# A change to a kernel

A Trainium2 kernel in raw Bass. Each change is traced through the code before it is run; then its result is given, and at the end why.

## The inputs

From the reference program:

~~~python
kernel_name = 'mk_adaln_attn_ffn_d1_seqx_r4_e64c4a'
~~~

The reference program's inputs, by name, type and shape:

~~~text
x: float32 [4, 512, 512]
fside_BxSxS_0: float32 [4, 512, 512]
cond_512: float32 [4, 128]
L0_cond_w: float32 [512]
L0_cond_u: float32 [512]
L0_attn_W_in: float32 [512, 512]
L0_attn_b_in: float32 [512]
L0_attn_W_decay: float32 [512, 512]
L0_attn_b_decay: float32 [512]
L0_attn_W_gate: float32 [512, 512]
L0_attn_b_gate: float32 [512]
L0_attn_W_out: float32 [512, 512]
L0_attn_b_out: float32 [512]
L0_attn_decay_bias: float32 [512]
L0_cond2_w: float32 [512]
L0_cond2_u: float32 [512]
L0_ffn_Wg: float32 [512, 8]
L0_ffn_w1: float32 [8, 512, 2048]
L0_ffn_w2: float32 [8, 2048, 512]
~~~

## The kernel

This version passes the check below.

~~~python
from contextlib import ExitStack
import math
import concourse.bass as bass
from concourse import mybir
F32 = mybir.dt.float32
F32R = mybir.dt.float32r
BF16 = mybir.dt.bfloat16
I32 = mybir.dt.int32
U32 = mybir.dt.uint32
ALU = mybir.AluOpType
ACT = mybir.ActivationFunctionType
AX = mybir.AxisListType
P = 128
B, T, C = 4, 512, 512
CT = C // P
TT = T // P
NE, DFF, TOPK = 8, 2048, 2
CAP = math.ceil(1.25 * B * T * TOPK / NE)
ST = CAP // P
ROW = C + NE + 1
NO_TOKEN = 1 << 20
CAPV, DEN_MIN = 30.0, 1e-8
FT = DFF // P
FC = 4
NC = FT // FC
PIECES = 2 * FC
W1C, W2C, U1C, U2C, BIN, BGATE, BOUT, BDEC, DBIAS = range(9)
GATE_TILES = [(0, e) for e in range(CT)] + [(m, e) for e in range(CT) for m in (1, 2)]
IN_PSUM = 2
Z_COPIES = len(GATE_TILES) - IN_PSUM
def first_batch(b):
    return isinstance(b, int) and b == 0
def at_least(b, n):
    return not isinstance(b, int) or b >= n
class Steps:
    def __init__(self, eng, sem, base):
        self.eng, self.sem, self.base, self.n = eng, sem, base, 0
    def mark(self, ins):
        ins.then_inc(self.sem, 1)
        self.n += 1
    def wait(self):
        self.eng.wait_ge(self.sem, self.base + self.n)
    def do(self, ins):
        self.mark(ins)
        self.wait()
def build_program(nc, x, fside, cond, w1c, u1c, W_in, b_in, W_decay, b_decay, W_gate, b_gate,
                  W_out, b_out, decay_bias, w2c, u2c, Wg, w1, w2, out):
    slots = nc.dram_tensor("slots", ((NE + 1) * CAP, ROW), F32, kind="Internal").ap()
    out_rows = out.rearrange("b t c -> (b t) c")
    with ExitStack() as ctx:
        def sb(name, shape, dt=F32):
            return ctx.enter_context(nc.sbuf_tensor(name, shape, dt))
        ident = sb("ident", [P, P])
        counts = sb("counts", [P, NE], I32)
        rows = sb("rows", [P, ST, ROW])
        with ExitStack() as conditionings:
            cond_buffers = [conditionings.enter_context(nc.sbuf_tensor(name, [P, 4, T], F32))
                            for name in ("scaled", "k_and_exp_k", "euk", "eukv", "sums_even", "sums_odd")]
        place0 = [sb(name, [P, FC, C], F32 if name[0] == "r" else F32R)
                  for name in ("raw1_0", "raw2_0", "w1h_0", "w1l_0", "w2h_0", "w2l_0")]
        load_sems = [ctx.enter_context(nc.semaphore(name)) for name in (
            "weights_in_even", "weights_in_odd", "rows_in", "weights_high", "weights_low")]
        with ExitStack() as phase:
            conditioning_and_routing(nc, phase, ident, counts, rows, cond_buffers, place0, load_sems, slots, out_rows, x, fside, cond, w1c, u1c,
                                     W_in, b_in, W_decay, b_decay, W_gate, b_gate, W_out, b_out,
                                     decay_bias, w2c, u2c, Wg, w1, w2)
        with ExitStack() as phase:
            experts(nc, phase, ident, counts, rows, place0, load_sems, slots, out_rows, w1, w2)
def load_chunk(sp, sems, raw1, raw2, w1, w2, e, c):
    sp.dma_start(raw1, w1[bass.ds(e, 1), :, c * FC * P:(c + 1) * FC * P].rearrange("o (t p) f -> p (o t) f", p=P)).then_inc(sems[c % 2], 16)
    sp.dma_start(raw2, w2[bass.ds(e, 1), c * FC * P:(c + 1) * FC * P, :].rearrange("o (t p) n -> p (o t) n", p=P)).then_inc(sems[c % 2], 16)
def load_slot_rows(sp, sem, rows, slots, e):
    sp.dma_start(rows[:], slots[bass.ds(e * CAP, CAP)].rearrange("(i p) c -> p i c", p=P)).then_inc(sem, 16)
def pieces(place):
    raw1, raw2, w1h, w1l, w2h, w2l = place
    return ([(raw1[:, n], w1h[:, n], w1l[:, n]) for n in range(CT)] +
            [(raw2[:, n], w2h[:, n], w2l[:, n]) for n in range(FC)])
def weight_high(nc, piece, s_wh):
    raw, high, _ = piece
    nc.scalar.activation(high, raw, ACT.Copy).then_inc(s_wh, 1)
def weight_low(nc, piece, s_wl):
    raw, high, low = piece
    nc.vector.tensor_tensor(low, raw, high.bitcast(F32), ALU.subtract).then_inc(s_wl, 1)
def conditioning_and_routing(nc, ctx, ident, counts, rows, cond_buffers, place0, load_sems, slots, out_rows, x, fside, cond, w1c, u1c,
                             W_in, b_in, W_decay, b_decay, W_gate, b_gate, W_out, b_out,
                             decay_bias, w2c, u2c, Wg, w1, w2):
    def sb(name, shape, dt=F32):
        return ctx.enter_context(nc.sbuf_tensor(name, shape, dt))
    def ps(name, shape, dt=F32):
        return ctx.enter_context(nc.psum_tensor(name, shape, dt))
    def sem(name):
        return ctx.enter_context(nc.semaphore(name))
    lower = sb("lower", [P, P], BF16)
    ones = sb("ones", [P, P], BF16)
    expert_no = sb("expert_no", [P, TT, NE])
    slot_base = sb("slot_base", [P, TT, NE])
    token_no = sb("token_no", [P, B * TT], U32)
    vec = sb("vec", [P, 9, CT])
    wm = sb("wm", [P, 4, CT, C])
    wg = sb("wg", [P, CT, NE])
    tf = sb("tf", [P, B])
    half_tf = sb("half_tf", [P, B])
    neg_scale = sb("neg_scale", [P, B])
    ew = sb("ew", [P, 2, CT])
    decay = sb("decay", [P, B * 2 * CT])
    one_m = sb("one_m", [P, B * 2 * CT])
    one_md2 = sb("one_md2", [P, B * 2 * CT])
    bdec = sb("bdec", [P, CT])
    x_rows = rows[:, 0:TT, 0:C]
    f_rows = sb("f_rows", [P, TT, C])
    xT = sb("xT", [P, 2, CT, T])
    kT = cond_buffers[1][:, 0:2]
    ek = cond_buffers[1][:, 2:4]
    ekv = sb("ekv", [P, 2, T])
    euk, eukv = (cond_buffers[n][:].rearrange("p (r c) t -> p r c t", r=2) for n in (2, 3))
    sums = [cond_buffers[n][:].rearrange("p (c n) t -> p c n t", c=2) for n in (4, 5)]
    scaled = cond_buffers[0][:].rearrange("p (c n) t -> p c n t", c=2)
    recip0 = sb("recip0", [P, 2, T])
    r1T = sb("r1T", [P, 2, CT, T])
    ratio2 = sb("ratio2", [P, 2, CT, T])
    sig = sb("sig", [P, CT, T])
    z_in = sb("z_in", [P, CT, T])
    z_dec = sb("z_dec", [P, CT, T])
    z_gate = sb("z_gate", [P, CT, T])
    x2_rows = sb("x2_rows", [P, TT, C])
    r2_rows = sb("r2_rows", [P, TT, ROW])
    logit = sb("logit", [P, TT, NE])
    top = sb("top", [P, TT, NE])
    top_i = sb("top_i", [P, TT, NE], U32)
    top_f = sb("top_f", [P, TT, NE])
    oh = sb("oh", [P, 2, TT, NE])
    sel = sb("sel", [P, TT, NE], BF16)
    carry = sb("carry", [P, NE], BF16)
    sel_sum = sb("sel_sum", [P, NE])
    pe_ = sb("prob", [P, TT, NE])
    psum_ = sb("prob_sum", [P, TT])
    slot_f = sb("slot_f", [P, TT, NE])
    slot_t = sb("slot_t", [P, TT, NE])
    dest_f = sb("dest_f", [P, 2, TT])
    dest = sb("dest", [P, 2, TT], U32)
    ps_f = ps("ps_f", [P, T])
    ps_x = ps("ps_x", [P, T])
    ps_mm = ps("ps_mm", [P, 3, T])
    bank = lambda e: ps_x[:] if e == 1 else ps_mm[:, (0, None, 1, 2)[e], :]
    ps_to = ps("ps_to", [P, C])
    ps_small = ps("ps_small", [P, 512])
    ps_logit = ps_small[:, 0:32].rearrange("p (i e) -> p i e", i=TT)
    ps_pos = ps_small[:, 32:64].rearrange("p (i e) -> p i e", i=TT)
    ps_count = ps_small[:, 64:72]
    ps_decay = ps("ps_decay", [P, 512])[:, 0:B * 2 * CT]
    s_vec, s_w, s_f_in, s_x_in = sem("vec_in"), sem("w_in"), sem("f_in"), sem("x_in")
    s_init, s_x2_out, s_x2_free, s_disp = sem("slots_init"), sem("x2_out"), sem("x2_rows_free"), sem("dispatched")
    s_pool_setup, s_template, s_consts = sem("pool_setup"), sem("template"), sem("consts_ready")
    s_setup_v, s_setup_a = sem("setup_dve"), sem("setup_act")
    s_f_tp, s_x_tp, s_k, s_xT = sem("f_transposed"), sem("x_transposed"), sem("k_ready"), sem("xT_ready")
    s_caps, s_ek, s_euk, s_ekv, s_eukv = sem("caps_ready"), sem("ek_ready"), sem("euk_ready"), sem("ekv_ready"), sem("eukv_ready")
    s_bwd, s_scaled, s_den, s_ln, s_rec, s_newton, s_ratio = (
        sem("bwd_done"), sem("scaled_ready"), sem("den_ready"), sem("ln_ready"), sem("recip_ready"),
        sem("newton_ready"), sem("ratio_ready"))
    s_fold, s_vt = sem("fold_steps"), sem("vectors_transposed")
    s_sig1, s_r1, s_mm, s_z, s_gates = sem("sig1_ready"), sem("r1_ready"), sem("mm_done"), sem("z_ready"), sem("gates_ready")
    s_rec_steps, s_y, s_wo, s_x2, s_sig2, s_r2 = (
        sem("recurrence_steps"), sem("y_ready"), sem("wout_done"), sem("x2_ready"), sem("sig2_ready"), sem("r2_ready"))
    s_to, s_ev_x2, s_ev_r2, s_logit = sem("rows_transposed"), sem("x2_rows_ready"), sem("r2_rows_ready"), sem("logits_done")
    s_route, s_shift, s_pexp, s_sel, s_pos, s_dest, s_count = (
        sem("route_steps"), sem("shift_ready"), sem("prob_exp"), sem("sel_ready"), sem("pos_done"), sem("dest_ready"), sem("count_done"))
    N_V = 9
    N_VEC = N_V + 1
    ROUTE_STEPS = 17 + 2 * TT
    vec_cond = z_gate[:, 0, :]
    vec_rows = z_gate[0:N_V * CT, 1, 0:P]
    block = ctx.enter_context(nc.Block())
    def col(b, c, ct):
        return bass.ds(b * (2 * CT) + (c * CT + ct), 1)
    @block.sync
    def _(sp):
        def load_f(b):
            sp.dma_start(f_rows[:], fside[bass.ds(b, 1)].rearrange("o (i p) c -> p (o i) c", p=P)).then_inc(s_f_in, 16)
        def load_x(b):
            sp.dma_start(x_rows, x[bass.ds(b, 1)].rearrange("o (i p) c -> p (o i) c", p=P)).then_inc(s_x_in, 16)
        def store(b):
            sp.wait_ge(s_ev_x2, TT * (b + 1))
            sp.dma_start(out_rows[bass.ds(b * T, T)].rearrange("(i p) c -> p i c", p=P), x2_rows[:]).then_inc(s_x2_out, 16)
            sp.wait_ge(s_x2_out, 16 * (b + 1))
            sp.sem_inc(s_x2_free, 1)
        def load_w(n):
            sp.dma_start(wm[:, n], (W_in, W_decay, W_gate, W_out)[n].rearrange("(t p) n -> p t n", p=P)).then_inc(s_w, 16)
        def clear_slots(first, last):
            for e in range(first, last):
                sp.dma_start(slots[e * CAP:(e + 1) * CAP, :].rearrange("(p i) c -> p i c", i=ST),
                             r2_rows[:, 0:1, :].to_broadcast([P, ST, ROW])).then_inc(s_init, 16)
        sp.sem_inc(s_x2_free, 1)
        sp.dma_start(vec_cond[:], cond.rearrange("b d -> (b d)").partition_broadcast(P)).then_inc(s_vec, 16)
        for n, vector in ((W1C, w1c), (W2C, w2c), (U1C, u1c), (U2C, u2c), (BIN, b_in), (BGATE, b_gate),
                          (BOUT, b_out), (BDEC, b_decay), (DBIAS, decay_bias)):
            sp.dma_start(vec_rows[n * CT:(n + 1) * CT, :], vector.rearrange("(t p) -> t p", p=P)).then_inc(s_vec, 16)
        load_f(0)
        load_x(0)
        load_w(0)
        load_w(1)
        sp.wait_ge(s_f_tp, CT)
        load_f(1)
        load_w(2)
        load_w(3)
        sp.dma_start(wg[:], Wg.rearrange("(t p) e -> p t e", p=P)).then_inc(s_w, 16)
        sp.wait_ge(s_x_tp, CT)
        load_x(1)
        sp.wait_ge(s_template, 2)
        clear_slots(1, NE // 2)
        for b in range(2, B):
            sp.wait_ge(s_f_tp, b * CT)
            load_f(b)
            sp.wait_ge(s_x_tp, b * CT)
            load_x(b)
            if b == 2:
                clear_slots(NE // 2, NE + 1)
        store(0)
        sp.wait_ge(s_f_tp, B * CT)
        load_f(B - 1)
        store(1)
        sp.wait_ge(s_ratio, B * CT)
        sp.wait_ge(s_eukv, B * CT + 1)
        load_chunk(sp, load_sems, place0[0][:], place0[1][:], w1, w2, 0, 0)
        with sp.Fori(2, B) as b:
            store(b)
        sp.wait_ge(s_x_tp, B * CT)
        sp.wait_ge(s_disp, 16 * (1 + TT * TOPK * B))
        load_slot_rows(sp, load_sems[2], rows, slots, 0)
        sp.wait_ge(s_f_in, 16 * (B + 1))
        sp.wait_ge(s_x2_out, 16 * B)
        sp.wait_ge(s_init, 16 * NE)
    @block.gpsimd
    def _(pool):
        g = nc.gpsimd
        setup = Steps(pool, s_pool_setup, 0)
        setup.mark(g.memset(ident[:], 0.0))
        setup.mark(g.memset(lower[:], 1.0))
        setup.do(g.memset(ones[:], 1.0))
        setup.mark(g.affine_select(out=ident[:], in_=ident[:], compare_op=ALU.not_equal, fill=1.0, base=0,
                                   pattern=[[-1, P]], channel_multiplier=1))
        setup.mark(g.affine_select(out=lower[:], in_=lower[:], compare_op=ALU.is_gt, fill=0.0, base=0,
                                   pattern=[[1, P]], channel_multiplier=-1))
        setup.mark(g.iota(expert_no[:], [[0, TT], [1, NE]], base=0, channel_multiplier=0,
                          allow_small_or_imprecise_dtypes=True))
        setup.mark(g.iota(slot_base[:], [[0, TT], [CAP, NE]], base=0, channel_multiplier=0,
                          allow_small_or_imprecise_dtypes=True))
        setup.mark(g.iota(token_no[:], [[P, B * TT]], base=0, channel_multiplier=1))
        g.memset(carry[:], 0.0).then_inc(s_consts, 1)
        def products(u, ct):
            r = ct % 2
            pool.wait_ge(s_ek, u + 1)
            if not isinstance(u, int) or u >= 2:
                pool.wait_ge(s_den, u - 1)
            g.tensor_tensor(ekv[:, r], ek[:, r], kT[:, r], ALU.mult).then_inc(s_ekv, 1)
            pool.wait_ge(s_euk, u + 1)
            g.tensor_tensor(eukv[:, r, 0], euk[:, r, 0], kT[:, r], ALU.mult)
            g.tensor_tensor(eukv[:, r, 1], euk[:, r, 1], kT[:, r], ALU.mult).then_inc(s_eukv, 1)
        def newton(u, ct):
            r = ct % 2
            for c in range(2):
                pool.wait_ge(s_rec, 2 * u + c + 1)
                g.tensor_tensor(sums[r][:, c, 1], sums[r][:, c, 1], recip0[:, c], ALU.mult)
                g.tensor_tensor(sums[r][:, c, 0], sums[r][:, c, 0], recip0[:, c], ALU.mult).then_inc(s_newton, 1)
        def conditioning(b):
            for s in range(CT + 1):
                if s >= 1:
                    newton(b * CT + (s - 1), s - 1)
                if s < CT:
                    products(b * CT + (s + 1), (s + 1) % CT)
        def dispatch(b):
            pool.wait_ge(s_ev_r2, TT * (b + 1))
            pool.wait_ge(s_dest, b + 1)
            pool.wait_ge(s_init, 16 * NE)
            pool.wait_ge(s_disp, 16 * (1 + TT * TOPK * b))
            pool.nop(nofuse=True)
            for i in range(TT):
                for k in range(TOPK):
                    pool.indirect_dma_start(
                        out=slots, out_offset=bass.IndirectOffsetOnAxis(ap=dest[:, k, i:i + 1], axis=0),
                        in_=r2_rows[:, i, :], in_offset=None, bounds_check=NE * CAP - 1, oob_is_err=False,
                    ).then_inc(s_disp, 16)
        products(0, 0)
        pool.wait_ge(s_template, 2)
        pool.dma_start(slots[0:CAP, :].rearrange("(p i) c -> p i c", i=ST),
                       r2_rows[:, 0:1, :].to_broadcast([P, ST, ROW])).then_inc(s_disp, 16)
        conditioning(0)
        conditioning(1)
        with pool.Fori(2, B) as b:
            conditioning(b)
            dispatch(b - 2)
        dispatch(B - 2)
        dispatch(B - 1)
        pool.wait_ge(s_disp, 16 * (1 + TT * TOPK * B))
    @block.tensor
    def _(pe):
        def transpose_f(b, ct):
            u = b * CT + ct
            if ct == 0:
                pe.wait_ge(s_f_in, 16 * (b + 1))
            if not (isinstance(u, int) and u == 0):
                pe.wait_ge(s_k, u)
            for i in range(TT):
                last = nc.tensor.transpose(ps_f[:, i * P:(i + 1) * P], f_rows[:, i, ct * P:(ct + 1) * P], ident[:])
            last.then_inc(s_f_tp, 1)
        def transpose_x(b, ct):
            if ct == 0:
                pe.wait_ge(s_x_in, 16 * (b + 1))
                if at_least(b, 2):
                    pe.wait_ge(s_x2, CT * (b - 1))
            if not (first_batch(b) and ct == 0):
                pe.wait_ge(s_xT, b * CT + ct)
            for i in range(TT):
                last = nc.tensor.transpose(ps_x[:, i * P:(i + 1) * P], x_rows[:, i, ct * P:(ct + 1) * P], ident[:])
            last.then_inc(s_x_tp, 1)
        def gate(b, k):
            m, e = GATE_TILES[k]
            if k == 0:
                pe.wait_ge(s_r1, b + 1)
            if k < 3 and at_least(b, 1):
                pe.wait_ge(s_x2, CT * (b - 1) + (1, 3, 4)[k])
            if k >= 3:
                pe.wait_ge(s_z, Z_COPIES * b + k - 2)
            for dt in range(CT):
                last = nc.tensor.matmul(ps_mm[:, k % 3, :], wm[:, m, dt, e * P:(e + 1) * P],
                                        r1T[:, bass.ds(b % 2, 1), dt, :].rearrange("p o t -> p (o t)"),
                                        start=(dt == 0), stop=(dt == CT - 1))
            last.then_inc(s_mm, 1)
        def project(b, x_done):
            for dt in range(CT):
                pe.wait_ge(s_y, CT * b + dt + 1)
                for e in range(CT):
                    if dt == 0 and e == 1:
                        pe.wait_ge(s_xT, CT * x_done)
                    if dt == 0 and e == 2:
                        pe.wait_ge(s_gates, CT * (b + 1))
                    last = nc.tensor.matmul(bank(e), wm[:, 3, dt, e * P:(e + 1) * P], z_gate[:, dt, :],
                                            start=(dt == 0), stop=(dt == CT - 1))
                    if dt == CT - 1:
                        last.then_inc(s_wo, 1)
        def x2_row(b, i):
            if i == 0:
                pe.wait_ge(s_x2, CT * (b + 1))
            else:
                pe.wait_ge(s_ev_x2, TT * b + i)
            for ct in range(CT):
                last = nc.tensor.transpose(ps_to[:, ct * P:(ct + 1) * P], z_dec[:, ct, i * P:(i + 1) * P], ident[:])
            last.then_inc(s_to, 1)
        def r2_row(b, i):
            if i == 0:
                pe.wait_ge(s_r2, b + 1)
                pe.wait_ge(s_ev_x2, TT * (b + 1))
            else:
                pe.wait_ge(s_ev_r2, TT * b + i)
            for ct in range(CT):
                last = nc.tensor.transpose(ps_to[:, ct * P:(ct + 1) * P], sig[:, ct, i * P:(i + 1) * P], ident[:])
            last.then_inc(s_to, 1)
        def logits(b):
            pe.wait_ge(s_r2, b + 1)
            for i in range(TT):
                for ct in range(CT):
                    last = nc.tensor.matmul(ps_logit[:, i, :], sig[:, ct, i * P:(i + 1) * P], wg[:, ct, :],
                                            start=(ct == 0), stop=(ct == CT - 1))
            last.then_inc(s_logit, 1)
        def places(b):
            pe.wait_ge(s_sel, b + 1)
            for i in range(TT):
                nc.tensor.matmul(ps_pos[:, i, :], lower[:], sel[:, i, :], start=True, stop=False)
                for j in range(i):
                    nc.tensor.matmul(ps_pos[:, i, :], ones[:], sel[:, j, :], start=False, stop=False)
                last = nc.tensor.matmul(ps_pos[:, i, :], ones[:], carry[:], start=False, stop=True)
            last.then_inc(s_pos, 1)
        def step(b, cond, gates, tail):
            if cond:
                transpose_f(b, 1)
            if tail:
                project(b - 2, b if cond else B)
            if cond:
                transpose_f(b, 2)
            for k in range(len(GATE_TILES)):
                if gates:
                    gate(b - 1, k)
                if tail and k < TT:
                    x2_row(b - 2, k)
                if tail and k == 5:
                    logits(b - 2)
                if tail and 5 <= k <= 8:
                    r2_row(b - 2, k - 5)
                if cond and k == 2:
                    transpose_f(b, 3)
                if cond and k == 5:
                    transpose_f(b + 1, 0)
                if cond and 6 <= k <= 9:
                    transpose_x(b, k - 6)
                if tail and k == 9:
                    places(b - 2)
        pe.wait_ge(s_pool_setup, 8)
        pe.wait_ge(s_vec, 16 * N_VEC)
        nc.tensor.transpose(ps_small[:, 0:N_V * CT], vec_rows, ident[0:N_V * CT, 0:N_V * CT]).then_inc(s_vt, 1)
        pe.wait_ge(s_consts, 2)
        transpose_f(0, 0)
        step(0, True, False, False)
        pe.wait_ge(s_w, 16 * 5)
        step(1, True, True, False)
        with pe.Fori(2, B) as b:
            step(b, True, True, True)
        step(B, False, True, True)
        step(B + 1, False, False, True)
        pe.wait_ge(s_dest, B)
        nc.tensor.matmul(ps_count, ones[:], carry[:], start=True, stop=True).then_inc(s_count, 1)
    @block.scalar
    def _(act):
        a = nc.scalar
        def copy_f(b, ct):
            u = b * CT + ct
            act.wait_ge(s_f_tp, u + 1)
            if at_least(u, 2):
                act.wait_ge(s_eukv, u - 1)
            a.activation(kT[:, ct % 2], ps_f[:], ACT.Copy).then_inc(s_k, 1)
        def copy_x(b, ct):
            act.wait_ge(s_x_tp, b * CT + ct + 1)
            if ct == 0 and at_least(b, 2):
                act.wait_ge(s_x2, CT * (b - 1))
            act.nop(nofuse=True)
            a.activation(xT[:, bass.ds(b % 2, 1), ct, :], ps_x[:].rearrange("p (o t) -> p o t", o=1),
                         ACT.Copy).then_inc(s_xT, 1)
        def exps(b, ct):
            u, r = b * CT + ct, ct % 2
            act.wait_ge(s_caps, u + 1)
            a.activation(ek[:, r], ek[:, r], ACT.Exp).then_inc(s_ek, 1)
            a.activation(euk[:, r], euk[:, r], ACT.Exp).then_inc(s_euk, 1)
        def scale(b, ct):
            u, r = b * CT + ct, ct % 2
            if at_least(u, 1):
                act.wait_ge(s_den, u)
            for c in range(2):
                act.wait_ge(s_bwd, 2 * u + c + 1)
                a.activation(scaled[:, c, :, 1:T], sums[r][:, c, :, 1:T], ACT.Copy,
                             scale=one_md2[:, col(b, c, ct)]).then_inc(s_scaled, 1)
        def first_reciprocal(b, ct):
            u, r = b * CT + ct, ct % 2
            act.wait_ge(s_den, u + 1)
            if not isinstance(b, int) or u >= 1:
                act.wait_ge(s_newton, 2 * u)
            for c in range(2):
                a.activation(recip0[:, c], sums[r][:, c, 1], ACT.Ln).then_inc(s_ln, 1)
            for c in range(2):
                act.wait_ge(s_ln, 2 * u + c + 1)
                a.activation(recip0[:, c], recip0[:, c], ACT.Exp, scale=-1.0).then_inc(s_rec, 1)
        def gate_source(k):
            m, e = GATE_TILES[k]
            return (z_in, z_dec, z_gate)[m], (vec[:, BIN, e:e + 1], bdec[:, e:e + 1], vec[:, BGATE, e:e + 1])[m], e
        def gate_sum(b, k):
            if k == 0 and at_least(b, 1):
                act.wait_ge(s_wo, CT * b)
            if k == CT and at_least(b, 1):
                act.wait_ge(s_to, 2 * TT * (b - 1) + TT)
            z, bias, e = gate_source(k)
            act.wait_ge(s_mm, 12 * b + k + 1)
            a.activation(z[:, e], ps_mm[:, k % 3, :], ACT.Identity, bias=bias).then_inc(s_z, 1)
        def inputs(b):
            act.wait_ge(s_z, Z_COPIES * b + CT)
            a.activation(z_in[:], z_in[:], ACT.Silu)
        def gate_functions(b):
            act.wait_ge(s_z, Z_COPIES * (b + 1))
            for k in range(CT, len(GATE_TILES)):
                z, bias, e = gate_source(k)
                if k < Z_COPIES:
                    last = a.activation(z[:, e], z[:, e], ACT.Sigmoid)
                else:
                    act.wait_ge(s_mm, 12 * b + k + 1)
                    last = a.activation(z[:, e], ps_mm[:, k % 3, :], ACT.Sigmoid, bias=bias)
                if GATE_TILES[k][0] == 2:
                    last.then_inc(s_gates, 1)
        def sigmoid_x(b):
            act.wait_ge(s_xT, CT * (b + 1))
            if at_least(b, 1):
                act.wait_ge(s_r1, b)
            if at_least(b, 2):
                act.wait_ge(s_to, 2 * TT * (b - 1))
            act.nop(nofuse=True)
            a.activation(sig[:], xT[:, bass.ds(b % 2, 1)].rearrange("p o c t -> p (o c) t"), ACT.Sigmoid).then_inc(s_sig1, 1)
        def sigmoid_x2(b, r1_done):
            act.wait_ge(s_x2, CT * (b + 1))
            act.wait_ge(s_r1, r1_done)
            a.activation(sig[:], z_dec[:], ACT.Sigmoid).then_inc(s_sig2, 1)
        def x2_row(b, i):
            if i == 0:
                act.wait_ge(s_x2_free, b + 1)
            act.wait_ge(s_to, 2 * TT * b + i + 1)
            a.activation(x2_rows[:, i], ps_to[:], ACT.Copy).then_inc(s_ev_x2, 1)
        def r2_row(b, i):
            if i == 0:
                act.wait_ge(s_init, 16 * NE)
                act.wait_ge(s_disp, 16 * (1 + TT * TOPK * b))
            act.wait_ge(s_to, 2 * TT * b + TT + i + 1)
            a.activation(r2_rows[:, i, 0:C], ps_to[:], ACT.Copy).then_inc(s_ev_r2, 1)
        def probabilities(b):
            act.wait_ge(s_shift, b + 1)
            a.activation(pe_[:], pe_[:], ACT.Exp).then_inc(s_pexp, 1)
        def step(b, cond, gates, tail):
            def sums_of(ks):
                if gates:
                    for k in ks:
                        gate_sum(b - 1, k)
            def unit(s):
                if cond:
                    copy_f(b if s + 1 < CT else b + 1, (s + 1) % CT)
                    if s >= 1:
                        first_reciprocal(b, s - 1)
                    scale(b, s)
                    exps(b if s + 1 < CT else b + 1, (s + 1) % CT)
            if cond:
                act.preload_act_table_set("natural_log_exp_and_others")
            unit(0)
            sums_of([0])
            if tail:
                x2_row(b - 2, 0)
            unit(1)
            sums_of([1])
            if tail:
                x2_row(b - 2, 1)
                sigmoid_x2(b - 2, b if cond else B)
                act.preload_act_table_set("natural_log_exp_and_others")
            sums_of([2])
            if tail:
                x2_row(b - 2, 2)
            if gates and not cond:
                act.wait_ge(load_sems[0], 32)
                for piece in pieces(place0):
                    weight_high(nc, piece, load_sems[3])
            unit(2)
            for k in (3, 4, 5, 6):
                sums_of([k])
                if tail and k == 3:
                    x2_row(b - 2, k)
                if tail and k >= 5:
                    r2_row(b - 2, k - 5)
            if cond:
                copy_x(b, 0)
            unit(3)
            for k in (7, 8):
                sums_of([k])
                if tail:
                    r2_row(b - 2, k - 5)
                if cond:
                    copy_x(b, k - 6)
            if tail:
                probabilities(b - 2)
            if cond:
                first_reciprocal(b, CT - 1)
            if gates:
                inputs(b - 1)
            sums_of([9])
            if cond:
                copy_x(b, CT - 1)
            if gates:
                gate_functions(b - 1)
            if cond:
                sigmoid_x(b)
        act.wait_ge(s_setup_v, 1)
        setup = Steps(act, s_setup_a, 0)
        setup.do(a.activation(ew[:], vec[:, W1C:W2C + 1, :], ACT.Exp))
        setup.do(a.activation(ew[:], ew[:], ACT.Exp, scale=-1.0))
        act.wait_ge(s_setup_v, 2)
        setup.do(a.activation(tf[:], tf[:], ACT.Sigmoid))
        act.wait_ge(s_consts, 2)
        copy_f(0, 0)
        exps(0, 0)
        step(0, True, False, False)
        step(1, True, True, False)
        with act.Fori(2, B) as b:
            step(b, True, True, True)
        step(B, False, True, True)
        step(B + 1, False, False, True)
    @block.vector
    def _(dve):
        v = nc.vector
        d0 = lambda b, c, ct, n: ps_decay[:, col(b, c, ct)].to_broadcast([P, n])
        setup = Steps(dve, s_setup_v, 0)
        dve.wait_ge(s_vt, 1)
        setup.do(v.tensor_copy(vec[:].rearrange("p n t -> p (n t)"), ps_small[:, 0:N_V * CT]))
        dve.wait_ge(s_vec, 16 * N_VEC)
        setup.mark(v.tensor_reduce(tf[:], vec_cond.rearrange("p (b d) -> p b d", b=B), AX.X, ALU.add))
        setup.mark(v.tensor_tensor(bdec[:], vec[:, BDEC], vec[:, DBIAS], ALU.add))
        dve.wait_ge(s_setup_a, 3)
        setup.mark(v.tensor_scalar(half_tf[:], tf[:], 0.5, 0.5, ALU.mult, ALU.add))
        setup.mark(v.tensor_scalar(neg_scale[:], tf[:], 0.2, 0.8, ALU.mult, ALU.add))
        setup.wait()
        setup.mark(v.tensor_scalar(neg_scale[:], neg_scale[:], -1.0, None, ALU.mult))
        for b in range(B):
            setup.mark(v.tensor_scalar(decay[:, b * 2 * CT:(b + 1) * 2 * CT], ew[:].rearrange("p c t -> p (c t)"),
                                       half_tf[:, b:b + 1], None, ALU.mult))
        setup.wait()
        setup.mark(v.tensor_copy(ps_decay, decay[:]))
        setup.mark(v.tensor_scalar(one_m[:], decay[:], -1.0, 1.0, ALU.mult, ALU.add))
        setup.wait()
        v.scalar_tensor_tensor(out=one_md2[:], in0=decay[:], scalar=1.0, in1=one_m[:], op0=ALU.add,
                               op1=ALU.mult).then_inc(s_consts, 1)
        v.memset(r2_rows[:, 0], 0.0).then_inc(s_template, 1)
        dve.wait_ge(s_template, 1)
        v.memset(r2_rows[:, 0, C + NE:ROW].bitcast(U32), NO_TOKEN).then_inc(s_template, 1)
        def caps(b, ct):
            u, r = b * CT + ct, ct % 2
            dve.wait_ge(s_k, u + 1)
            if at_least(u, 2):
                dve.wait_ge(s_den, u - 1)
            v.tensor_scalar(ek[:, r], kT[:, r], CAPV, None, ALU.min)
            for c in range(2):
                last = v.tensor_scalar(euk[:, r, c], kT[:, r], vec[:, U1C + c, ct:ct + 1], CAPV, ALU.add, ALU.min)
            last.then_inc(s_caps, 1)
        def backward(b, ct):
            u, r = b * CT + ct, ct % 2
            dve.wait_ge(s_ekv, u + 1)
            if at_least(u, 2):
                dve.wait_ge(s_ratio, u - 1)
            for c in range(2):
                v.tensor_tensor_scan(sums[r][:, c, 1, ::-1], d0(b, c, ct, T), ek[:, r, ::-1], 0.0, ALU.mult, ALU.add)
                v.tensor_tensor_scan(sums[r][:, c, 0, ::-1], d0(b, c, ct, T), ekv[:, r, ::-1], 0.0, ALU.mult, ALU.add).then_inc(s_bwd, 1)
        def fold(b, ct):
            u, r = b * CT + ct, ct % 2
            steps = Steps(dve, s_fold, 6 * u)
            for c in range(2):
                dve.wait_ge(s_scaled, 2 * u + c + 1)
                for n in range(2):
                    s = sums[r][:, c, n]
                    ins = v.tensor_tensor_scan(s[:, 1:T], d0(b, c, ct, T - 1), scaled[:, c, n, 1:T], s[:, 0:1], ALU.mult, ALU.add)
                    if n == 1:
                        steps.mark(ins)
            steps.wait()
            steps.mark(v.tensor_tensor(sums[r][:, 0, 1], sums[r][:, 0, 1], euk[:, r, 0], ALU.add))
            steps.mark(v.tensor_tensor(sums[r][:, 1, 1], sums[r][:, 1, 1], euk[:, r, 1], ALU.add))
            dve.wait_ge(s_eukv, u + 1)
            steps.mark(v.tensor_tensor(sums[r][:, 0, 0], sums[r][:, 0, 0], eukv[:, r, 0], ALU.add))
            steps.do(v.tensor_tensor(sums[r][:, 1, 0], sums[r][:, 1, 0], eukv[:, r, 1], ALU.add))
            v.tensor_scalar(sums[r][:, :, 1], sums[r][:, :, 1], DEN_MIN, None, ALU.max).then_inc(s_den, 1)
        def ratio(b, ct):
            u, r = b * CT + ct, ct % 2
            for c, dst in enumerate((r1T, ratio2)):
                dve.wait_ge(s_newton, 2 * u + c + 1)
                if ct == 0 and at_least(b, 2):
                    dve.wait_ge(*((s_mm, 12 * (b - 1)) if c == 0 else (s_r2, b - 1)))
                last = v.scalar_tensor_tensor(out=dst[:, bass.ds(b % 2, 1), ct, :],
                                              in0=sums[r][:, c, 1].rearrange("p (o t) -> p o t", o=1), scalar=2.0,
                                              in1=sums[r][:, c, 0].rearrange("p (o t) -> p o t", o=1),
                                              op0=ALU.subtract, op1=ALU.mult)
            last.then_inc(s_ratio, 1)
        def first_out(b):
            dve.wait_ge(s_sig1, b + 1)
            dve.wait_ge(s_ratio, CT * (b + 1))
            r1 = r1T[:, bass.ds(b % 2, 1)].rearrange("p o c t -> p (o c) t")
            v.scalar_tensor_tensor(out=r1, in0=r1, scalar=neg_scale[:, bass.ds(b, 1)], in1=sig[:],
                                   op0=ALU.mult, op1=ALU.mult).then_inc(s_r1, 1)
        def recurrence(b):
            steps = Steps(dve, s_rec_steps, 2 * CT * b)
            for e in range(CT):
                dve.wait_ge(s_gates, CT * b + e + 1)
                steps.do(v.scalar_tensor_tensor(out=z_in[:, e], in0=z_dec[:, e], scalar=1.0, in1=z_in[:, e],
                                                op0=ALU.subtract, op1=ALU.mult))
                steps.do(v.tensor_tensor_scan(z_in[:, e], z_dec[:, e], z_in[:, e], 0.0, ALU.mult, ALU.subtract))
                v.tensor_tensor(z_gate[:, e], z_gate[:, e], z_in[:, e], ALU.mult).then_inc(s_y, 1)
        def residual(b):
            for e in range(CT):
                dve.wait_ge(s_wo, CT * b + e + 1)
                if e == 0:
                    dve.wait_ge(s_y, CT * (b + 1))
                v.scalar_tensor_tensor(out=z_dec[:, e:e + 1], in0=bank(e).rearrange("p (o t) -> p o t", o=1), scalar=vec[:, BOUT, e:e + 1],
                                       in1=xT[:, bass.ds(b % 2, 1), e, :], op0=ALU.add, op1=ALU.add).then_inc(s_x2, 1)
        def second_out(b):
            dve.wait_ge(s_sig2, b + 1)
            v.scalar_tensor_tensor(out=sig[:], in0=ratio2[:, bass.ds(b % 2, 1)].rearrange("p o c t -> p (o c) t"),
                                   scalar=neg_scale[:, bass.ds(b, 1)], in1=sig[:],
                                   op0=ALU.mult, op1=ALU.mult).then_inc(s_r2, 1)
        bc = lambda ap: ap.to_broadcast([P, TT, NE])
        def select(b, st):
            dve.wait_ge(s_logit, b + 1)
            st.do(v.tensor_copy(logit[:], ps_logit))
            dve.nop(nofuse=True)
            for i in range(TT):
                st.mark(v.max(top[:, i], logit[:, i]))
            st.wait()
            v.tensor_tensor(pe_[:], logit[:], bc(top[:, :, 0:1]), ALU.subtract).then_inc(s_shift, 1)
            for i in range(TT):
                st.mark(v.max_index(top_i[:, i], top[:, i], logit[:, i]))
            st.wait()
            st.do(v.tensor_copy(top_f[:], top_i[:]))
            for k in range(TOPK):
                st.mark(v.tensor_tensor(oh[:, k], expert_no[:], bc(top_f[:, :, k:k + 1]), ALU.is_equal))
            st.wait()
            v.tensor_tensor(sel[:], oh[:, 0], oh[:, 1], ALU.add).then_inc(s_sel, 1)
            dve.wait_ge(s_sel, b + 1)
            st.mark(v.tensor_reduce(sel_sum[:], sel[:].rearrange("p i e -> p e i"), AX.X, ALU.add))
        def place(b, st):
            dve.wait_ge(s_ev_r2, TT * (b + 1))
            st.mark(v.tensor_copy(r2_rows[:, :, C + NE:ROW].bitcast(U32),
                                  token_no[:, bass.ds(b * TT, TT)].rearrange("p (i o) -> p i o", o=1)))
            dve.wait_ge(s_pexp, b + 1)
            st.do(v.tensor_reduce(psum_[:], pe_[:], AX.X, ALU.add))
            st.do(v.reciprocal(psum_[:], psum_[:]))
            st.mark(v.tensor_tensor(r2_rows[:, :, C:C + NE], pe_[:], bc(psum_[:].rearrange("p (i o) -> p i o", o=1)), ALU.mult))
            dve.wait_ge(s_pos, b + 1)
            st.do(v.tensor_scalar(slot_t[:], ps_pos, float(CAP), float(NO_TOKEN), ALU.is_ge, ALU.mult))
            st.do(v.tensor_tensor(slot_f[:], ps_pos, slot_t[:], ALU.add))
            st.do(v.tensor_tensor(slot_f[:], slot_f[:], slot_base[:], ALU.add))
            for k in range(TOPK):
                st.do(v.tensor_tensor(slot_t[:], slot_f[:], oh[:, k], ALU.mult))
                st.do(v.tensor_reduce(dest_f[:, k], slot_t[:], AX.X, ALU.add))
            st.do(v.tensor_tensor(carry[:], carry[:], sel_sum[:], ALU.add))
            dve.wait_ge(s_disp, 16 * (1 + TT * TOPK * b))
            v.tensor_copy(dest[:], dest_f[:]).then_inc(s_dest, 1)
            assert st.n == ROUTE_STEPS, st.n
        dve.wait_ge(s_consts, 2)
        dve.wait_ge(s_pool_setup, 8)
        def step(b, cond, gates, tail):
            st = Steps(dve, s_route, ROUTE_STEPS * (b - 2)) if tail else None
            for s in range(CT):
                if cond:
                    backward(b, s)
                    caps(b if s + 1 < CT else b + 1, (s + 1) % CT)
                if tail and s == 0:
                    residual(b - 2)
                if cond:
                    fold(b, s)
                if tail and s == 1:
                    second_out(b - 2)
                if gates and not cond and s == 1:
                    for n, piece in enumerate(pieces(place0)):
                        dve.wait_ge(load_sems[3], n + 1)
                        weight_low(nc, piece, load_sems[4])
                if tail and s == 2:
                    select(b - 2, st)
                if cond and s >= 1:
                    ratio(b, s - 1)
            if cond:
                ratio(b, CT - 1)
            if gates:
                recurrence(b - 1)
            if cond:
                first_out(b)
            if tail:
                place(b - 2, st)
        caps(0, 0)
        step(0, True, False, False)
        step(1, True, True, False)
        with dve.Fori(2, B) as b:
            step(b, True, True, True)
        step(B, False, True, True)
        step(B + 1, False, False, True)
        dve.wait_ge(s_count, 1)
        v.tensor_copy(counts[:], ps_count).then_inc(s_count, 1)
        dve.wait_ge(s_count, 2)
def experts(nc, ctx, ident, counts, rows, place0, load_sems, slots, out_rows, w1, w2):
    def sb(name, shape, dt=F32):
        return ctx.enter_context(nc.sbuf_tensor(name, shape, dt))
    def ps(name, shape, dt=F32):
        return ctx.enter_context(nc.psum_tensor(name, shape, dt))
    def sem(name):
        return ctx.enter_context(nc.semaphore(name))
    place1 = [sb(name, [P, FC, C], F32 if name[0] == "r" else F32R)
              for name in ("raw1_1", "raw2_1", "w1h_1", "w1l_1", "w2h_1", "w2l_1")]
    ring = [place0, place1]
    raw1, raw2, w1h, w1l, w2h, w2l = ([place[n] for place in ring] for n in range(6))
    xh, xl = sb("xh", [P, 2, CT, CAP], F32R), sb("xl", [P, 2, CT, CAP], F32R)
    hh, hl = sb("hh", [P, 2, CAP], F32R), sb("hl", [P, 2, CAP], F32R)
    y = sb("y", [P, ST, C])
    gate = sb("gate", [P, ST])
    token = sb("token", [P, ST], U32)
    ps_y = ps("ps_y", [P, ST, C])
    ps_h = ps("ps_h", [P, 2, 512])
    ps_t = ps("ps_t", [P, CT, P])
    s_w, (s_rows, s_wh, s_wl) = load_sems[:2], load_sems[2:]
    s_tp, s_xh, s_xl = sem("rows_transposed2"), sem("x_high"), sem("x_low")
    s_h, s_hh, s_hl, s_f = sem("hidden_done"), sem("hidden_high"), sem("hidden_low"), sem("hidden_used")
    s_y, s_ya, s_yv = sem("y_done"), sem("y_even"), sem("y_odd")
    s_gate, s_token, s_add = sem("gate_ready"), sem("token_ready"), sem("rows_added")
    s_y0 = sem("y_cleared")
    SPLIT_AT = {0: range(0, 0), 1: range(0, 3), 2: range(3, 7), 3: range(7, 8)}
    TURN_AT = {3: 0, 5: 1, 7: 2, 9: 3, 11: 4}
    HALF = P // 2
    CLASSES = range(4 * HALF, CAP + 1, HALF)
    def by_class(eng, e, body):
        count = eng.value_load(counts[0:1, bass.ds(e, 1)], min_val=0, max_val=B * T)
        def choose(classes):
            if len(classes) == 1:
                body(classes[0])
                return
            middle = (len(classes) - 1) // 2
            with eng.If(count < classes[middle] + 1):
                choose(classes[:middle + 1])
            with eng.Else():
                choose(classes[middle + 1:])
        choose(CLASSES)
    def slot_tiles(n):
        return [(i, min(P, n - i * P)) for i in range(-(-n // P))]
    def hidden_parts(f, n):
        return ((0, 0, n // 2, 1), (1, n // 2, n, 1)) if n > 512 else ((f % 2, 0, n, 2),)
    def turned(e, i):
        return ps_y[:, i, :].rearrange("p (t q) -> p t q", q=P) if isinstance(e, int) else ps_t[:]
    block = ctx.enter_context(nc.Block())
    @block.sync
    def _(sp):
        def weights(e, c):
            load_chunk(sp, s_w, raw1[c % 2][:], raw2[c % 2][:], w1, w2, e, c)
        def expert(e):
            for c in range(NC):
                if not (isinstance(e, int) and c < 2):
                    sp.wait_ge(s_wl, PIECES * (e * NC + (c - 1)))
                if not (isinstance(e, int) and c == 0):
                    weights(e, c)
                if c == 1:
                    sp.wait_ge(s_tp, ST * (e + 1))
                    sp.wait_ge(s_gate, e + 1)
                    sp.wait_ge(s_token, e + 1)
                    load_slot_rows(sp, s_rows, rows, slots, e + 1)
        expert(0)
        with sp.Fori(1, NE) as e:
            expert(e)
        sp.wait_ge(s_wl, PIECES * (NE * NC - 1))
        weights(0, 0)
        sp.wait_ge(s_w[0], 32 * (NE * NC // 2 + 1))
        sp.wait_ge(s_w[1], 32 * (NE * NC // 2))
        sp.wait_ge(s_rows, 16 * (NE + 1))
    @block.gpsimd
    def _(pool):
        nc.gpsimd.memset(y[:], 0.0).then_inc(s_y0, 1)
        def expert(e, first):
            pool.wait_ge(s_rows, 16 * (e + 1))
            if not first:
                pool.wait_ge(s_add, 16 * ST * e)
            pool.nop(nofuse=True)
            nc.gpsimd.tensor_copy(token[:], rows[:, :, C + NE:ROW].bitcast(U32).rearrange("p i o -> p (i o)")).then_inc(s_token, 1)
            pool.wait_ge(s_token, e + 1)
            pool.wait_ge(s_ya, e + 2)
            pool.wait_ge(s_yv, e + 2)
            pool.wait_ge(s_y0, 1)
            pool.nop(nofuse=True)
            for i in range(ST):
                pool.indirect_dma_start(
                    out=out_rows, out_offset=bass.IndirectOffsetOnAxis(ap=token[:, i:i + 1], axis=0),
                    in_=y[:, i, :], in_offset=None, bounds_check=B * T - 1, oob_is_err=False,
                    compute_op=ALU.add).then_inc(s_add, 16)
        expert(0, True)
        with pool.Fori(1, NE) as e:
            expert(e, False)
        pool.wait_ge(s_add, 16 * ST * NE)
    @block.tensor
    def _(pe):
        def turn(e, i):
            pe.wait_ge(s_rows, 16 * (e + 1))
            if not isinstance(e, int):
                pe.wait_ge(s_xl, ST * e + i)
            for ct in range(CT):
                last = nc.tensor.transpose(turned(e, i)[:, ct, :], rows[:, i, ct * P:(ct + 1) * P], ident[:])
            last.then_inc(s_tp, 1)
        def up(e, par, f, n):
            g = e * NC + f // FC
            if f % FC == 0:
                pe.wait_ge(s_wl, PIECES * (g + 1))
            if f == 0:
                pe.wait_ge(s_xl, ST * (e + 1))
            hidden = e * FT + f
            r, j = (f // FC) % 2, f % FC
            for k, (bank, lo, hi, signals) in enumerate(hidden_parts(f, n)):
                if n > 512:
                    pe.wait_ge(s_hl, 2 * hidden + (k + 1))
                else:
                    pe.wait_ge(s_hl, 2 * hidden + (2 if f == 0 else 0))
                for dt in range(CT):
                    wcol = slice(j * P, (j + 1) * P)
                    o = ps_h[:, bank, 0:hi - lo]
                    nc.tensor.matmul(o, w1h[r][:, dt, wcol], xh[:, par, dt, lo:hi], start=(dt == 0), stop=False)
                    nc.tensor.matmul(o, w1h[r][:, dt, wcol], xl[:, par, dt, lo:hi], start=False, stop=False)
                    last = nc.tensor.matmul(o, w1l[r][:, dt, wcol], xh[:, par, dt, lo:hi], start=False, stop=(dt == CT - 1))
                last.then_inc(s_h, signals)
        def down(e, f, n):
            if f == 0:
                pe.wait_ge(s_ya, e + 1)
                pe.wait_ge(s_yv, e + 1)
            pe.wait_ge(s_hl, 2 * (e * FT + f) + 4)
            r, j = (f // FC) % 2, f % FC
            for i, m in slot_tiles(n):
                tok = slice(i * P, i * P + m)
                nc.tensor.matmul(ps_y[0:m, i, :], hh[:, f % 2, tok], w2h[r][:, j], start=(f == 0), stop=False)
                nc.tensor.matmul(ps_y[0:m, i, :], hl[:, f % 2, tok], w2h[r][:, j], start=False, stop=False)
                last = nc.tensor.matmul(ps_y[0:m, i, :], hh[:, f % 2, tok], w2l[r][:, j], start=False, stop=(f == FT - 1))
            last.then_inc(s_y if f == FT - 1 else s_f, 1)
        for i in range(ST):
            turn(0, i)
        with pe.Fori(0, NE // 2) as pair:
            for par in range(2):
                e = pair * 2 + par
                def body(n):
                    up(e, par, 0, n)
                    for f in range(FT):
                        if f + 1 < FT:
                            up(e, par, f + 1, n)
                        if f in TURN_AT:
                            turn(e + 1, TURN_AT[f])
                        down(e, f, n)
                by_class(pe, e, body)
    @block.scalar
    def _(act):
        a = nc.scalar
        def token_high(e, par, i):
            act.wait_ge(s_tp, ST * e + i + 1)
            a.activation(xh[:, par, :, i * P:(i + 1) * P], turned(e, i), ACT.Copy).then_inc(s_xh, 1)
        act.sem_inc(s_ya, 1)
        for i in range(ST):
            token_high(0, 0, i)
        with act.Fori(0, NE // 2) as pair:
            for par in range(2):
                e = pair * 2 + par
                def body(n):
                    for f in range(FT):
                        hidden = e * FT + f
                        if f >= 2:
                            act.wait_ge(s_f, e * (FT - 1) + (f - 1))
                        for k, (bank, lo, hi, signals) in enumerate(hidden_parts(f, n)):
                            act.wait_ge(s_h, 2 * hidden + (k + signals))
                            a.activation(hh[:, f % 2, lo:hi], ps_h[:, bank, 0:hi - lo], ACT.Relu).then_inc(s_hh, signals)
                        c = f // FC
                        for q in SPLIT_AT[f % FC]:
                            if q == 0 and c > 0:
                                act.wait_ge(s_f, e * (FT - 1) + c * FC)
                            if q == 0:
                                act.wait_ge(s_w[(c + 1) % 2], 32 * (e * (NC // 2) + ((c + 1) // 2 + 1)))
                            weight_high(nc, pieces(ring[(c + 1) % 2])[q], s_wh)
                        if f in TURN_AT:
                            token_high(e + 1, 1 - par, TURN_AT[f])
                    act.wait_ge(s_y, e + 1)
                    act.wait_ge(s_gate, e + 1)
                    act.wait_ge(s_y0, 1)
                    act.wait_ge(s_token, e + 1)
                    for i, m in slot_tiles(n)[0::2]:
                        last = a.activation(y[0:m, i], ps_y[0:m, i, :], ACT.Copy, scale=gate[0:m, i:i + 1])
                    last.then_inc(s_ya, 1)
                by_class(act, e, body)
    @block.vector
    def _(dve):
        v = nc.vector
        def token_low(e, par, i):
            dve.wait_ge(s_xh, ST * e + i + 1)
            s = slice(i * P, (i + 1) * P)
            v.tensor_tensor(xl[:, par, :, s], turned(e, i), xh[:, par, :, s].bitcast(F32), ALU.subtract).then_inc(s_xl, 1)
        dve.sem_inc(s_hl, 2)
        dve.sem_inc(s_yv, 1)
        for i in range(ST):
            token_low(0, 0, i)
        with dve.Fori(0, NE // 2) as pair:
            for par in range(2):
                e = pair * 2 + par
                dve.wait_ge(s_rows, 16 * (e + 1))
                dve.wait_ge(s_ya, e + 1)
                dve.wait_ge(s_yv, e + 1)
                v.tensor_copy(gate[:], rows[:, :, bass.ds(e + C, 1)].rearrange("p i o -> p (i o)")).then_inc(s_gate, 1)
                def body(n):
                    for f in range(FT):
                        for k, (bank, lo, hi, signals) in enumerate(hidden_parts(f, n)):
                            dve.wait_ge(s_hh, 2 * (e * FT + f) + (k + signals))
                            v.scalar_tensor_tensor(out=hl[:, f % 2, lo:hi], in0=ps_h[:, bank, 0:hi - lo], scalar=0.0,
                                                   in1=hh[:, f % 2, lo:hi].bitcast(F32), op0=ALU.max,
                                                   op1=ALU.subtract).then_inc(s_hl, signals)
                        c = f // FC
                        for q in SPLIT_AT[f % FC]:
                            dve.wait_ge(s_wh, PIECES * (e * NC + (c + 1)) + q + 1)
                            weight_low(nc, pieces(ring[(c + 1) % 2])[q], s_wl)
                        if f in TURN_AT:
                            token_low(e + 1, 1 - par, TURN_AT[f])
                    dve.wait_ge(s_y, e + 1)
                    dve.wait_ge(s_gate, e + 1)
                    dve.wait_ge(s_y0, 1)
                    dve.wait_ge(s_token, e + 1)
                    for i, m in slot_tiles(n)[1::2]:
                        last = v.tensor_scalar(y[0:m, i], ps_y[0:m, i, :], gate[0:m, i:i + 1], None, ALU.mult)
                    last.then_inc(s_yv, 1)
                by_class(dve, e, body)
_INS = ["x", "fside_BxSxS_0", "cond_512", "L0_cond_w", "L0_cond_u", "L0_attn_W_in", "L0_attn_b_in",
        "L0_attn_W_decay", "L0_attn_b_decay", "L0_attn_W_gate", "L0_attn_b_gate", "L0_attn_W_out",
        "L0_attn_b_out", "L0_attn_decay_bias", "L0_cond2_w", "L0_cond2_u", "L0_ffn_Wg", "L0_ffn_w1", "L0_ffn_w2"]
def kernel(**inputs):
    import numpy as _np
    import concourse.bacc as _bacc
    from concourse import mybir as _mybir
    from concourse.bass_utils import run_bass_kernel_spmd as _run
    nc = _bacc.Bacc("TRN2", target_bir_lowering=False, num_devices=1)
    arrays, args = {}, []
    for name in _INS:
        a = _np.ascontiguousarray(inputs[name])
        arrays[f"in_{name}_dram"] = a
        args.append(nc.dram_tensor(f"in_{name}_dram", a.shape, _mybir.dt.from_np(a.dtype), kind="ExternalInput").ap())
    args.append(nc.dram_tensor("out_0_dram", (B, T, C), _mybir.dt.float32, kind="ExternalOutput").ap())
    build_program(nc, *args)
    r = _run(nc, [arrays], core_ids=[0])
    return r.results[0]["out_0_dram"]
~~~

## The check

Each version is built for the chip and then run in the instruction-level simulator with its race detector on. The run must end, and the outputs must be finite and agree with the reference within bounds. A version can fail by a data race, a semaphore race, a deadlock, NaN or inf, wrong values, a read of memory that it has not written, or a refusal by the build. The simulator fills memory that was never written with NaN and refuses most reads of bytes that still belong to an earlier tile.

## Change 1, to the kernel above

~~~diff
--- before.py
+++ after.py
@@ -157,6 +157,7 @@
     s_bwd, s_scaled, s_den, s_ln, s_rec, s_newton, s_ratio = (
         sem("bwd_done"), sem("scaled_ready"), sem("den_ready"), sem("ln_ready"), sem("recip_ready"),
         sem("newton_ready"), sem("ratio_ready"))
+    s_own = sem("numerator_own_term")
     s_fold, s_vt = sem("fold_steps"), sem("vectors_transposed")
     s_sig1, s_r1, s_mm, s_z, s_gates = sem("sig1_ready"), sem("r1_ready"), sem("mm_done"), sem("z_ready"), sem("gates_ready")
     s_rec_steps, s_y, s_wo, s_x2, s_sig2, s_r2 = (
@@ -257,8 +258,12 @@
             g.tensor_tensor(eukv[:, r, 1], euk[:, r, 1], kT[:, r], ALU.mult).then_inc(s_eukv, 1)
         def newton(u, ct):
             r = ct % 2
+            pool.wait_ge(s_den, u + 1)
+            for c in range(2):
+                g.tensor_tensor(sums[r][:, c, 0], sums[r][:, c, 0], eukv[:, r, c], ALU.add).then_inc(s_own, 1)
             for c in range(2):
                 pool.wait_ge(s_rec, 2 * u + c + 1)
+                pool.wait_ge(s_own, 2 * u + c + 1)
                 g.tensor_tensor(sums[r][:, c, 1], sums[r][:, c, 1], recip0[:, c], ALU.mult)
                 g.tensor_tensor(sums[r][:, c, 0], sums[r][:, c, 0], recip0[:, c], ALU.mult).then_inc(s_newton, 1)
         def conditioning(b):
@@ -618,7 +623,7 @@
                 v.tensor_tensor_scan(sums[r][:, c, 0, ::-1], d0(b, c, ct, T), ekv[:, r, ::-1], 0.0, ALU.mult, ALU.add).then_inc(s_bwd, 1)
         def fold(b, ct):
             u, r = b * CT + ct, ct % 2
-            steps = Steps(dve, s_fold, 6 * u)
+            steps = Steps(dve, s_fold, 4 * u)
             for c in range(2):
                 dve.wait_ge(s_scaled, 2 * u + c + 1)
                 for n in range(2):
@@ -629,9 +634,7 @@
             steps.wait()
             steps.mark(v.tensor_tensor(sums[r][:, 0, 1], sums[r][:, 0, 1], euk[:, r, 0], ALU.add))
             steps.mark(v.tensor_tensor(sums[r][:, 1, 1], sums[r][:, 1, 1], euk[:, r, 1], ALU.add))
-            dve.wait_ge(s_eukv, u + 1)
-            steps.mark(v.tensor_tensor(sums[r][:, 0, 0], sums[r][:, 0, 0], eukv[:, r, 0], ALU.add))
-            steps.do(v.tensor_tensor(sums[r][:, 1, 0], sums[r][:, 1, 0], eukv[:, r, 1], ALU.add))
+            steps.wait()
             v.tensor_scalar(sums[r][:, :, 1], sums[r][:, :, 1], DEN_MIN, None, ALU.max).then_inc(s_den, 1)
         def ratio(b, ct):
             u, r = b * CT + ct, ct % 2
~~~

### Trace

1. Hunks in order.
- Hunk 1 adds semaphore `s_own`.
- Hunk 2 makes Pool's `newton` wait `s_den` ≥ u+1, add `eukv[:, r, c]` into `sums[r][:, c, 0]` twice (incrementing `s_own`), then wait `s_own` before the multiplies.
- Hunk 3 changes the `s_fold` base from 6u to 4u.
- Hunk 4 removes DVE's `wait_ge(s_eukv, u + 1)` and both numerator adds, and places `steps.wait()` before the DEN_MIN clamp.

2. Counts. `fold` marks one scan per c (2), then two `euk` adds, so 4 per unit. At u=0 the waits are 2 and 4; at u=1, 6 and 8; at u=15, 62 and 64. Base 4u matches. `s_own` rises by 2 per unit: u=0 waits 1, 2; u=8 waits 17, 18; u=15 waits 31, 32. Only Pool increments it, in order.

3. Operand legality. Both add inputs and the output are SBUF F32 of [P, T], so Pool never touches PSUM. `eukv` sits in a cond buffer with the same 512-column rows.

4. Can Pool's add overlap DVE's numerator scans? Per c, the n=0 scan precedes the marked n=1 scan. DVE waits for the marks before the clamp, whose completion raises `s_den`. Pool waits for that. The clamp writes only n=1 bytes, so the two are disjoint and ordered.

5. Who relied on the removed `s_eukv` wait? Take `euk` and `kT` first: Pool's `products(u)` reads them and unit u+2 overwrites them. `copy_f` for unit u+2 waits `s_eukv` ≥ u+1 before writing `kT`, and `caps` for u+2 waits `s_k` ≥ u+3. That chain still covers both buffers.

6. DVE's `euk` adds need ACT's exponentials. They stood before the removed wait already. `exps(u)` precedes `scale(u)` on ACT's strict FIFO and DVE waits `s_scaled`, so this remains ordered.

7. Reuse of `eukv[r]` by `products(u+2)`. Pool order is products(0), products(1), newton(0), products(2), newton(1), products(3) and so on. newton(u) waits `s_own` ≥ 2u+2 before products(u+2), so both reads have completed. The weight load that `weight_low`'s write over `eukv` follows waits `s_ratio` ≥ 16, which follows `s_newton`. Closed.

8. Now the new read of `eukv[:, r, c]` in newton(u): which wait proves products(u) complete? For u=1, newton(0) stands between, and its `s_own` wait is on a Pool instruction issued after products(1). For u=8, newton(7) lies between products(8) and newton(8). Given completion in program order these are covered.

9. For u=0 there is no earlier newton. Pool issues products(0), the template DMA, products(1), then waits `s_den` ≥ 1 and reads `eukv[:, 0, 0]`. Does `s_den`=1 imply `s_eukv`=1?
- DVE: `backward(0,0)` waits `s_ekv` ≥ 1, which is the product before the `eukv` ones. `caps(0,1)` waits `s_k` ≥ 2. `fold(0,0)` waits `s_scaled` 1, 2. The clamp follows.
- ACT: unit(0) runs `copy_f(0,1)` with u=1, so `at_least(u, 2)` gives no `s_eukv` wait; `scale(0,0)` waits `s_bwd`.
- products(1) waits `s_ek` and `s_euk` ≥ 2, both from `exps(0,1)`, whose own wait is on `s_caps`.
- None of these reaches `s_eukv`.

10. Does the later `s_rec` wait help? ACT's unit(1) runs `copy_f(0,2)`, waiting `s_eukv` ≥ 1, before `first_reciprocal(0,0)`. So `s_rec` ≥ 1 would imply it, but both new adds are issued before that wait. Previously DVE's own `s_eukv` wait fed `s_den`; that link has gone.

11. Does Pool program order suffice? The Trainium skill's GPSIMD page says completion does not hold back the next Pool instruction, and names stale reads where a different core wrote the partitions. Here each core reads its own 16 partitions, so that named hazard does not apply directly. The code still takes semaphores for same-engine read-after-write: Pool's setup waits between memset and `affine_select`, and ACT waits `s_ln` although another Ln intervenes. A detector ordering accesses by semaphores would find the u=0 read unordered.

12. Deadlock. newton(0) needs `s_den`=1, which needs only products(0)'s `ekv`. products(u≥2) needs `s_den` ≥ u−1, already met by newton(u−2). No cycle. Values keep scans, own term, then reciprocal multiply; the finite-value path is unchanged.

13. The one gap is the first unit's Pool write of `eukv` followed by a Pool read with no covering wait. It is present on every schedule as a missing edge, though three later Pool products make physical staleness unlikely. The forecast is a data race report at newton(0); a pass remains possible if same-core Pool order counts as ordering.

Verdict before the run: it fails with a data race (chance of passing: 36 in 100).

### Result

The version failed with a data race.

~~~text
RaceCondition: Single-core race (core 0)
READ(eukv) without proper synchronization with prior op WRITE(eukv) which is Pool instruction #16, but this READ is only synchronized with Pool instructions through #15.
Prior Instruction I-151 :  PL TensorTensor wait:S[euk_ready]>=1 out=[dt.float32@eukv_set:[[2048, 128], [1, 512]]] in=[dt.float32@euk_set:[[2048, 128], [1, 512]], dt.float32@k_and_exp_k_set:[[2048, 128], [1, 512]]] op=AluOpType.mult 
Current Instruction I-161 :  PL TensorTensor wait:S[den_ready]>=1 out=[dt.float32@sums_even_set:[[2048, 128], [1, 512]]] in=[dt.float32@sums_even_set:[[2048, 128], [1, 512]], dt.float32@eukv_set:[[2048, 128], [1, 512]]] op=AluOpType.add  update:S[numerator_own_term]++1
~~~

## Trying a fix

Step 9 found it. Prior I-151, Pool instruction #16, waits `euk_ready` ≥ 1 and writes `eukv` in `products(0, 0)`; current I-161 is `newton`'s first add, holding only `den_ready` ≥ 1. Pool is synchronized through #15. The missing edge is `s_eukv` ≥ u+1, needed before Pool's add, where the value is read.

~~~diff
--- before.py
+++ after.py
@@ -260,4 +260,5 @@
             r = ct % 2
             pool.wait_ge(s_den, u + 1)
+            pool.wait_ge(s_eukv, u + 1)
             for c in range(2):
                 g.tensor_tensor(sums[r][:, c, 0], sums[r][:, c, 0], eukv[:, r, c], ALU.add).then_inc(s_own, 1)
~~~

`s_eukv` reaches u+1 when the second `eukv` product of `products(u)` completes, so both `eukv` writes precede the adds at every unit. That product is issued before `newton(u)` and needs nothing from it, so no cycle arises. No count changes: the `s_fold` base of 4u and two `s_own` marks per unit stand. The remaining risk is a second unordered access that this report hid; the buffer-reuse chains through `s_own`, `s_k` and `s_ratio` appear closed. Chance of passing: 88 in 100.

The patched version passed the check.

The pass confirms that the added wait removes the reported race and lets the run end; the patched version was not run on a chip. It cures the fault with a real completion edge. For u ≥ 1 the wait adds no order, since newton(u-1)'s `s_own` waits already cover products(u). The change keeps all it set out to do: both numerator adds stay on Pool, and DVE's clamp still does not wait for `s_eukv`.

## Why change 1 failed

To the race detector, Pool program order alone does not order a write and a later read of the same bytes; a wait that covers the write's completion, or an explicit drain, must do so. The message shows that rule at work. Before the change, `dve.wait_ge(s_eukv, u + 1)` in `fold` protected these reads. The Trainium skill's GPSIMD page states the hazard for partitions that a different core wrote. Here each core reads what it wrote, so on that page's account a chip is likely unharmed.

The trace in hindsight. Steps 9 and 10 decided it: they traced `s_den` back to the `ekv` product alone and showed that the `s_rec` path comes too late. The result settles step 11's doubt: the checker does not take same-core Pool order as ordering. Step 8 was not tested alone: the report stops at unit 0, and the patched version waits in every unit. Step 13's remark on physical staleness stays unproved on a chip.

To carry over. When work moves from one engine to the engine that produced its input, check that some completion wait still covers that input before the read, and trace the first unit separately, where no earlier unit's waits cover it indirectly: here `newton(0)` has no `newton` before it.
